# A change to a kernel

A Trainium2 kernel in raw Bass. Each change is traced through the code before it is run; then its result is given, and at the end why.

## The inputs

From the reference program:

~~~python
kernel_name = 'mk_seq_preln_d1_jaxref_r4_d73c2d'
_drawn_inputs = setup_inputs
def setup_inputs(seed: int=0):
    np.random.seed(seed)
    _w = jnp.asarray
    def _L0_attn_setup():
        import jax, jax.numpy as jnp
        import numpy as np
        D_MODEL = 256
        NUM_HEADS = 16
        B, S = (1, 1024)
        key = jax.random.key(seed)
        kx, kq, kk, kv, ko = jax.random.split(key, 5)
        std = (1.0 / D_MODEL) ** 0.5
        def trunc(k):
            return std * jax.random.truncated_normal(k, -3.0, 3.0, (D_MODEL, D_MODEL), dtype=jnp.float32)
        return {'x': jax.random.normal(kx, (B, S, D_MODEL), dtype=jnp.float32), 'W_Q': trunc(kq), 'W_K': trunc(kk), 'W_V': trunc(kv), 'W_O': trunc(ko)}
    _L0_attn_in = _L0_attn_setup()
    def _L0_ffn_setup():
        import jax, jax.numpy as jnp
        import numpy as np
        HIDDEN = 256
        MOE_FF = 128
        SHARED_FF = 704
        NUM_EXPERTS = 16
        TOP_K = 2
        NORM_TOPK = True
        key = jax.random.key(seed)
        ks = jax.random.split(key, 8)
        s = 0.02
        return {'layer_input': jax.random.normal(ks[0], (1, 512, HIDDEN), dtype=jnp.float32), 'gate_w': jax.random.normal(ks[1], (NUM_EXPERTS, HIDDEN), dtype=jnp.float32) * s, 'w_gate_up': jax.random.normal(ks[2], (NUM_EXPERTS, HIDDEN, 2 * MOE_FF), dtype=jnp.float32) * s, 'w_down': jax.random.normal(ks[3], (NUM_EXPERTS, MOE_FF, HIDDEN), dtype=jnp.float32) * s, 'shared_w_gate': jax.random.normal(ks[4], (SHARED_FF, HIDDEN), dtype=jnp.float32) * s, 'shared_w_up': jax.random.normal(ks[5], (SHARED_FF, HIDDEN), dtype=jnp.float32) * s, 'shared_w_down': jax.random.normal(ks[6], (HIDDEN, SHARED_FF), dtype=jnp.float32) * s, 'shared_gate_w': jax.random.normal(ks[7], (1, HIDDEN), dtype=jnp.float32) * s}
    _L0_ffn_in = _L0_ffn_setup()
    _d = {'L0_attn_x': _L0_attn_in['x'], 'L0_attn_W_Q': _L0_attn_in['W_Q'], 'L0_attn_W_K': _L0_attn_in['W_K'], 'L0_attn_W_V': _L0_attn_in['W_V'], 'L0_attn_W_O': _L0_attn_in['W_O'], 'L0_ffn_gate_w': _L0_ffn_in['gate_w'], 'L0_ffn_w_gate_up': _L0_ffn_in['w_gate_up'], 'L0_ffn_w_down': _L0_ffn_in['w_down'], 'L0_ffn_shared_w_gate': _L0_ffn_in['shared_w_gate'], 'L0_ffn_shared_w_up': _L0_ffn_in['shared_w_up'], 'L0_ffn_shared_w_down': _L0_ffn_in['shared_w_down'], 'L0_ffn_shared_gate_w': _L0_ffn_in['shared_gate_w']}
    _x0 = _d['L0_attn_x']
    _d['L0_attn_x'] = jax.random.normal(jax.random.fold_in(jax.random.key(seed), 1), (8, 512, 256), dtype=_x0.dtype)
    del _x0
    return _d
def setup_inputs(seed=0):
    import zlib
    import numpy as np
    out = dict(_drawn_inputs(seed))
    spreads = {}
    factors = {'L0_ffn_gate_w': 7.261,
     'L0_ffn_w_gate_up': 6.734,
     'L0_ffn_w_down': 6.73,
     'L0_ffn_shared_w_gate': 4.117,
     'L0_ffn_shared_w_up': 4.06,
     'L0_ffn_shared_w_down': 4.078,
     'L0_ffn_shared_gate_w': 8.0}
    for name, (base, spread) in spreads.items():
        noise = np.random.default_rng([zlib.crc32(name.encode()), seed]).standard_normal(out[name].shape)
        drawn = base * np.exp(spread * noise) if base else spread * noise
        out[name] = jnp.asarray(drawn.astype(out[name].dtype))
    for name, factor in factors.items():
        out[name] = (out[name] * factor).astype(out[name].dtype)
    return out
~~~

## The kernel

This version passes the check below. Parts that the changes do not touch are left out, as marked.

~~~python
import concourse.bass as bass
from concourse import mybir
from contextlib import ExitStack
P = 128
B, S, D = 8, 512, 256
H, DH = 16, 16
DK = D // P
TB = S // P
NT = B * TB
HU = 8
GH = 4
UNITS = H // HU
# ... lines 13 to 24 left out
BANK = 512
PAIRS = 5
PAIR = 2 * BANK
def block_of(head, kt):
    slot, half = divmod(head, HALVES)
# ... lines 30 to 55 left out
    before, this, after = it >= 1, it < B, it + 1 < B
# ... lines 57 to 84 left out
class Schedule:
    def __init__(self):
# ... lines 87 to 89 left out
        assert len(self.place) == len(self.steps)
# ... lines 91 to 93 left out
        for engine in ("act", "dve"):
            self.totals[engine] = self.sums(lambda kind: EMPTIED_BY.get(kind) == engine)
# ... lines 96 to 116 left out
def is_number(value, *which):
    return isinstance(value, int) and value in which
class Chain:
    def __init__(self, engine, sem):
        self.engine, self.sem, self.n = engine, sem, 0
# ... lines 122 to 124 left out
    def wait(self):
        self.engine.wait_ge(self.sem, self.n)
class Ticks(Chain):
    def __init__(self, engine, sem, tiny):
        super().__init__(engine, sem)
# ... lines 130 to 134 left out
def exact_product(pe, out, stationary, moving, start, stop):
    (s_hi, s_lo), (m_hi, m_lo) = stationary, moving
    pe.matmul(out, s_hi, m_hi, start=start, stop=False)
    pe.matmul(out, s_hi, m_lo, start=False, stop=False)
    return pe.matmul(out, s_lo, m_hi, start=False, stop=stop)
def build_attention(nc, ctx, ident, stacks, projected, w_lo, x, wq, wk, wv, wo, gates, shared_up, shared_down, logits_all, top, index,
# ... lines 141 to 143 left out
    def sb(name, shape, dt):
        return ctx.enter_context(nc.sbuf_tensor(name, shape, dt))
    def ps(name, shape):
        return ctx.enter_context(nc.psum_tensor(name, shape, f32))
    def sem(name):
        return ctx.enter_context(nc.semaphore(name))
    w_hi = sb("w_hi", [P, 4, DK, D], f32r)
# ... lines 151 to 154 left out
    zeros = sb("zeros", [P, D], f32)
    xb = sb("xb", [P, TB, D], f32)
    xn = sb("xn", [P, TB, D], f32)
# ... lines 158 to 171 left out
    assert len(chunks) == 6
    v_aug = [sb(f"v_aug{n}", [P, TB, H, STRIP], f32) for n in range(2)]
    probs = sb("probs", [P, GROUPS, PAIRS * PAIR], f32)
    wstage = probs[:, 0, 0:4 * DK * D].rearrange("p (n k d) -> p n k d", n=4, k=DK)
# ... lines 176 to 180 left out
    o_tok = sb("o_tok", [P, TB, D], f32)
    oT_hi, oT_lo = sb("oT_hi", [P, DK, S], f32r), sb("oT_lo", [P, DK, S], f32r)
    x1 = sb("x1", [P, TB, D], f32)
    xn2 = sb("xn2", [P, TB, D], f32)
# ... lines 185 to 189 left out
    ps_w = ps("ps_w", [P, BANKS, BANK])
# ... lines 191 to 217 left out
    ZERO_DMAS = MOE_TILES // 4
# ... lines 219 to 230 left out
    def _(sp):
# ... lines 232 to 253 left out
        def zero_rows(n):
            if n == 0:
                sp.wait_ge(zeros_made, 1)
            sp.dma_start(xg_dram[n * 4:(n + 1) * 4].rearrange("t p d -> p t d"), zeros[:, :].unsqueeze(1).to_broadcast([P, 4, D])).then_inc(zero_rows_out, 16)
# ... lines 258 to 265 left out
        def body(it):
# ... lines 267 to 270 left out
            if before:
# ... lines 272 to 274 left out
                sp.dma_start(x1[:, :, :], x_v[it - 1]).then_inc(xres_in, 16)
# ... lines 276 to 288 left out
            if before:
                sp.wait_ge(freed["dve"], plan.freed("O", (it - 1, 1))[1])
                sp.dma_start(x1_v[it - 1], x1[:, :, :]).then_inc(x1_out, 16)
# ... lines 292 to 324 left out
    def _(pool):
# ... lines 326 to 328 left out
        def layer_norm(n, source, target, apply=True):
# ... lines 330 to 339 left out
            for t in range(TB):
                out = pool.tensor_scalar(out=target[:, t, :], in0=source[:, t, :], scalar1=mv[:, t, 0:1],
                                         scalar2=rstd[n][:, t:t + 1], op0=ALU.subtract, op1=ALU.mult)
# ... lines 343 to 354 left out
        def norm_x(b):
# ... lines 356 to 358 left out
            layer_norm(0, xb, xn).then_inc(xn_done, 1)
        def norm_x1(b):
# ... lines 361 to 365 left out
            if b < B - 1:
                layer_norm(1, x1, xn2).then_inc(xn2_done, 1)
            else:
                layer_norm(1, x1, xn2, apply=False)
        chain.step(pool.memset(minus_half[:, :], -0.5))
        chain.step(pool.memset(ident[:, :], 0.0))
# ... lines 372 to 374 left out
        for m in (ident, ident16):
# ... lines 376 to 381 left out
        layer_norm(0, xb, xn, apply=False)
# ... lines 383 to 387 left out
        def shared_lower(n):
            _, hi, lo = chunks[n]
            pool.wait_ge(shared_hi, n + 1)
            pool.tensor_tensor(out=lo, in0=stage[:, n % 2, 0:hi.shape[1]], in1=hi.bitcast(f32), op=ALU.subtract).then_inc(shared_lo, 1)
# ... lines 392 to 412 left out
    def _(act):
        def split_weights(n):
            act.wait_ge(weights_in[n], 16)
            for k in range(DK):
                for u in range(UNITS):
                    act.activation(weight_view(w_hi[:, n, k], n, u), weight_source(n, k, u), ACT.Copy).then_inc(w_hi_made, 1)
        def step(kind, which):
# ... lines 420 to 422 left out
            if kind == "xT":
                act.activation(xT_hi[:, which[1], :], bank, ACT.Copy).then_inc(hi_done, 1)
            elif kind == "Q":
                if which[0]:
                    act.wait_ge(stack_out, 16 * WRITES_U * (UNITS * (which[0] - 1) + which[1] + 1))
                act.activation(qk_sb[which[1]][:, 0, 0, :], bank, ACT.Copy, scale=SCALE).then_inc(hi_done, 1)
            elif kind == "K":
                act.activation(qk_sb[which[1]][:, 1, 0, :], bank, ACT.Copy).then_inc(hi_done, 1)
            elif kind == "oTT":
                act.activation(oT_hi[:, which[1], :], bank, ACT.Copy).then_inc(hi_done, 1)
            elif kind == "mT":
# ... lines 434 to 436 left out
                act.activation(max_row[u][:, :], bank[0:HU, :], ACT.Copy).then_inc(freed["act"], 1)
            elif kind == "V":
                b, n = which
                act.activation(v_aug[b % 2][:, 2 * n:2 * n + 2, :, 0:DH], bank.rearrange("p (t h d) -> p t h d", t=2, h=H), ACT.Copy)\
                   .then_inc(freed["act"], 1)
            elif kind == "x2T":
                act.activation(x2T[:, which[1], :], bank, ACT.Copy).then_inc(freed["act"], 1)
            elif kind == "S":
# ... lines 445 to 449 left out
                for half in range(HALVES):
                    act.activation(probs[:, g, p * PAIR + half * BANK:p * PAIR + (half + 1) * BANK],
                                   ps_w[:, plan.bank(kind, which, half), :], ACT.Exp).then_inc(exp_done, 1)
            elif kind == "PV":
# ... lines 454 to 458 left out
                act.activation(o_raw[:, G % 2, :], ps_w[:, plan.bank(kind, which), :], ACT.Copy).then_inc(o_copied, 1)
            elif kind == "W":
                hi = chunks[which][1]
                act.wait_ge(shared_in[which % 2], 16 * (which // 2 + 1))
                act.activation(hi, stage[:, which % 2, 0:hi.shape[1]], ACT.Copy).then_inc(shared_hi, 1)
# ... lines 464 to 469 left out
    def _(dve):
        ticks = Ticks(dve, dve_ticks, lambda: dve.memset(dve_scratch[:, :], 0.0))
        chain = Chain(dve, dve_chain)
        def normalised(n, source, target, done):
            for t in range(TB):
                out = dve.tensor_scalar(out=target[:, t, :], in0=source[:, t, :], scalar1=mean_var[n][:, t, 0:1],
                                        scalar2=rstd[n][:, t:t + 1], op0=ALU.subtract, op1=ALU.mult)
# ... lines 477 to 485 left out
        def lower(kind, which, hi_part, lo_part, scale=1.0):
            dve.wait_ge(hi_done, plan.upto("hi", kind, which))
            dve.scalar_tensor_tensor(out=lo_part, in0=ps_w[:, plan.bank(kind, which), :], scalar=scale,
                                     in1=hi_part.bitcast(f32), op0=ALU.mult, op1=ALU.subtract).then_inc(freed["dve"], 1)
        def step(kind, which):
# ... lines 491 to 508 left out
            elif kind == "oT":
# ... lines 510 to 514 left out
                dve.tensor_tensor(out=o_tok[:, :, head * DH:(head + GH) * DH].rearrange("p t (h d) -> p t h d", h=GH), in0=v[:, :, :, 0:DH],
                                  in1=inverse[:, :, :].unsqueeze(3).to_broadcast([P, TB, GH, DH]), op=ALU.mult).then_inc(freed["dve"], 1)
            elif kind == "O":
# ... lines 518 to 520 left out
                dve.tensor_tensor(out=x1[:, 2 * n:2 * n + 2, :], in0=bank.rearrange("p (t d) -> p t d", t=2),
                                  in1=x1[:, 2 * n:2 * n + 2, :], op=ALU.add).then_inc(freed["dve"], 1)
# ... lines 523 to 525 left out
            elif kind == "moments_x1":
                dve.wait_ge(freed["dve"], plan.freed("O", (which, 1))[1])
                moments(1, x1)
                if which == B - 1:
                    dve.wait_ge(rstd_done, 2)
                    normalised(1, x1, xn2, xn2_done)
# ... lines 532 to 542 left out
        def split_weights(n):
            for k in range(DK):
                for u in range(UNITS):
                    dve.wait_ge(w_hi_made, (n * DK + k) * UNITS + u + 1)
                    dve.tensor_tensor(out=weight_view(w_lo[:, n, k], n, u), in0=weight_source(n, k, u),
                                      in1=weight_view(w_hi[:, n, k], n, u).bitcast(f32), op=ALU.subtract).then_inc(w_lo_made, 1)
# ... lines 549 to 552 left out
        normalised(0, xb, xn, xn_done)
# ... lines 554 to 561 left out
    def _(pe):
# ... lines 563 to 566 left out
        def transposed(kind, which, source):
            out, k = bank_for(kind, which), which[1]
            for t in range(TB):
                made = pe.transpose(out[:, t * P:(t + 1) * P], source[:, t, k * P:(k + 1) * P], ident[:, :])
            made.then_inc(work_ready, 1)
        def project_qk(kind, which):
            out, n, u = bank_for(kind, which), ("Q", "K").index(kind), which[1]
            cols = slice(u * P, (u + 1) * P)
            for k in range(DK):
                made = exact_product(pe, out, (w_hi[:, n, k, cols], w_lo[:, n, k, cols]), (xT_hi[:, k, :], xT_lo[:, k, :]),
                                     start=k == 0, stop=k == DK - 1)
            made.then_inc(work_ready, 1)
        def project_tokens(kind, which, parts, n):
            out = bank_for(kind, which)
            for t in (2 * which[1], 2 * which[1] + 1):
                for k in range(DK):
                    made = exact_product(pe, out[:, (t % 2) * D:(t % 2 + 1) * D], tuple(v[:, k, t * P:(t + 1) * P] for v in parts),
# ... lines 584 to 600 left out
        def score_pair(b, u, g, p):
# ... lines 602 to 604 left out
            for kt in range(TB):
                for hh in range(GH):
                    pair, col, width = block_of(hh, kt)
                    if pair == p:
                        slot, half = divmod(g * GH + hh, HALVES)
# ... lines 610 to 623 left out
        def max_rows(b, u):
            out = bank_for("mT", (b, u))
            pe.wait_ge(freed["dve"], plan.freed("max", (b, u, len(MAX_JOBS) - 1, HALVES - 1))[1])
            for t in range(TB):
                made = pe.transpose(out[0:HU, t * P:(t + 1) * P], neg_max[u][:, t, :], ident[:, :])
            made.then_inc(work_ready, 1)
        def step(kind, which):
            if kind == "xT":
                if which[1] == 0:
                    pe.wait_ge(xn_done, which[0] + 1)
                transposed(kind, which, xn)
# ... lines 635 to 652 left out
            elif kind == "oT":
# ... lines 654 to 656 left out
                for t in range(TB):
                    made = pe.transpose(out[:, t * P:(t + 1) * P], o_raw[:, G % 2, t * P:(t + 1) * P], ident[:, :])
# ... lines 659 to 686 left out
            step(kind, which)
        for part in plan.batches[1:]:
            for kind, which in part:
                step(kind, which)
FF = 704
FT = (FF + P - 1) // P
FF_LAST = FF - (FT - 1) * P
F = 128
EW = DK * 2 * F + D
# ... lines 696 to 702 stand in the diff
SLOTS = MOE_TILES * P
HALF = B // 2
PER = E // HALF
assert PER % 2 == 0 and PER == TB
def ffn_views(stacks, projected, w_lo):
    up_hi, up_lo, down_hi = stacks[:, 0:UP_COLS], stacks[:, UP_COLS:2 * UP_COLS], stacks[:, 2 * UP_COLS:2 * UP_COLS + DOWN_COLS]
    down_lo = w_lo[:, 0:3].rearrange("p n k d -> p (n k d)")
    stage, rows, others = (projected[:, a:b].bitcast(mybir.dt.float32)
                           for a, b in ((0, 2 * EW), (2 * EW, 2 * EW + TB * D), (2 * EW + TB * D, 2 * EW + 2 * TB * D)))
    return ((up_hi, up_lo), (down_hi, down_lo), stage.rearrange("p (two n) -> p two n", two=2),
            rows.rearrange("p (t d) -> p t d", t=TB), others.rearrange("p (t d) -> p t d", t=TB))
def build_ffn(nc, ctx, stacks, projected, w_lo, logits_all, top, index, slots, experts_of_four, weight, gate, x1_dram, xn2_dram, xg_dram, yg_dram, y1_dram,
              ident, experts, out):
    f32, f32r, bf16 = mybir.dt.float32, mybir.dt.float32r, mybir.dt.bfloat16
    ALU, ACT, AX = mybir.AluOpType, mybir.ActivationFunctionType, mybir.AxisListType
    def sb(name, shape, dt=f32):
        return ctx.enter_context(nc.sbuf_tensor(name, shape, dt))
    def sem(name):
        return ctx.enter_context(nc.semaphore(name))
    (up_hi, up_lo), (down_hi, down_lo), stage, xn, x1 = ffn_views(stacks, projected, w_lo)
    ex = sb("ex", [P, E, 2, EW], f32r)
    places, first = {}, 2 * EW + 2 * TB * D
    for name, size in (("iota_e", E), ("iota_t", MOE_TILES), ("index_f", NT * 2), ("args", 2 * NT), ("exps", 2 * NT), ("total", E),
                       ("tiles_f", E), ("tiles_to", E), ("tiles_from", E), ("base", E), ("slot_f", 2 * NT), ("expert_f", MOE_TILES)):
        places[name] = projected[:, first:first + size].bitcast(f32)
        first += size
    iota_e, iota_t, total, tiles_f, tiles_to, tiles_from, base, expert_f = (
        places[n] for n in ("iota_e", "iota_t", "total", "tiles_f", "tiles_to", "tiles_from", "base", "expert_f"))
    index_f = places["index_f"].rearrange("p (t c) -> p t c", c=2)
    args, exps, slot_f = (places[n].rearrange("p (c t) -> p c t", c=2) for n in ("args", "exps", "slot_f"))
    earlier, ones = sb("earlier", [P, P], bf16), sb("ones", [P, P], bf16)
    both, tiles_i = sb("both", [P, NT, E], bf16), sb("tiles_i", [P, E], mybir.dt.int32)
    xT_hi = stacks[:, 2 * UP_COLS + DOWN_COLS:2 * UP_COLS + DOWN_COLS + DK * S].rearrange("p (k t) -> p k t", k=DK)
# ... lines 736 to 748 stand in the diff
    excl, one_col = incl, counted[:, 2]
    rank = counted[:, 3].rearrange("p (t e) -> p t e", t=NT)
    slot_of = rank
    passed = y1[:, :, :].rearrange("p t d -> p (t d)")[:, 0:MOE_TILES // 2 * E].rearrange("p (n e) -> p n e", e=E)
    ps = ctx.enter_context(nc.psum_tensor("ps_f", [P, 8, BANK], f32))
    stage_in, w_hi_done, w_split = [sem("stage_in0"), sem("stage_in1")], sem("w_hi_done"), sem("w_split")
    xn_in, x1_in, x1_left = sem("xn_in"), sem("x1_in_f"), sem("x1_left")
    xT_ready, xT_hi_done, xT_split = sem("xT_ready"), sem("xT_hi_done"), sem("xT_split")
# ... lines 757 to 763 stand in the diff
    m_down, m_y = sem("m_down"), sem("m_y")
    gathered = [sem(f"gathered{n}") for n in range(4)]
    consts_done, consts_raw, args_ready, exps_ready = sem("consts_done"), sem("consts_raw"), sem("args_ready"), sem("exps_ready")
    choices_ready, counts_ready, counts_left = sem("choices_ready"), sem("counts_ready"), sem("counts_left")
    routing_steps, slots_ready, routed, pool_split = sem("routing_steps"), sem("slots_ready"), sem("routed"), sem("pool_split")
    y1_in, first_added, both_added, result_out = sem("y1_in"), sem("first_added"), sem("both_added"), sem("result_out")
    rows = lambda d: d.rearrange("(b t p) d -> b p t d", p=P, t=TB)
    x1_v, xn2_v, y1_v = rows(x1_dram), rows(xn2_dram), rows(y1_dram)
    out_v = out.rearrange("b (t p) d -> b p t d", p=P)
    xg_pairs, yg_pairs = (v.rearrange("(q t) p d -> q p t d", t=2) for v in (xg_dram, yg_dram))
    SCATTERS = 2 * TB * 16
    def item(view, n):
        return view[n] if isinstance(n, int) else view[bass.ds(n, 1)].squeeze(0)
    def two_halves(ahead, first_half, between, second_half):
        for start, half in ((0, first_half), (HALF, second_half)):
            if start:
                between()
# ... lines 781 to 791 stand in the diff
        return P if j < FT - 1 else FF_LAST
    block = ctx.enter_context(nc.Block())
    @block.sync
    def _(sp):
        def load_xn(b):
            sp.dma_start(xn[:, :, :], item(xn2_v, b)).then_inc(xn_in, 16)
        def load_x1(b):
            sp.wait_ge(x1_left, 16 * b)
            sp.dma_start(x1[:, :, :], item(x1_v, b)).then_inc(x1_in, 16)
        def load_next_xn(b, more):
            if more:
                sp.wait_ge(xT_ready, DK * (b + 1))
                load_xn(b + 1)
        def first_half(b, more):
            for i in range(PER):
                e = b * PER + i
                if i == 2:
                    load_next_xn(b, more)
                    load_x1(b)
                if 2 <= e < PER + 2:
                    sp.wait_ge(pool_split, e - 1)
                elif e >= PER + 2:
                    sp.wait_ge(w_split, e - 1 - PER)
# ... lines 815 to 837 stand in the diff
        def second_half(b, more):
            load_x1(b)
            load_next_xn(b, more)
            sp.wait_ge(both_added, 2 * TB * (b - HALF) + TB)
            sp.dma_start(item(out_v, b - HALF), y1[:, :, :]).then_inc(result_out, 16)
            if more:
                sp.wait_ge(result_out, 16 * (b - HALF + 1))
                load_y1(b - HALF + 1)
            sp.wait_ge(both_added, 2 * TB * (b - HALF + 1))
            sp.dma_start(item(out_v, b), x1[:, :, :]).then_inc(x1_left, 16)
# ... lines 848 to 851 left out
    def _(pool):
        xg_rows, yg_rows = (v.rearrange("n p d -> (n p) d") for v in (xg_dram, yg_dram))
        pool.iota(iota_e[:, :], pattern=[[1, E]], base=0, channel_multiplier=0, allow_small_or_imprecise_dtypes=True).then_inc(consts_done, 1)
        pool.iota(iota_t[:, :], pattern=[[1, MOE_TILES]], base=0, channel_multiplier=0, allow_small_or_imprecise_dtypes=True).then_inc(consts_done, 1)
# ... lines 856 to 861 left out
        for e in range(PER):
            pool.wait_ge(w_hi_done, e + 1)
            pool.tensor_tensor(out=expert(e, 1, 0, EW), in0=stage[:, e % 2, :], in1=expert(e, 0, 0, EW).bitcast(f32),
                               op=ALU.subtract).then_inc(pool_split, 1)
        pool.wait_ge(slots_ready, 1)
        for b in range(2):
            pool.dma_start(srow[:, b], xn2_v[b]).then_inc(rows_in[b], 16)
        for n in range(NT):
            b, t = divmod(n, TB)
            if t == 0:
                pool.wait_ge(rows_in[b % 2], 16 * (b // 2 + 1))
            if t == 3 and 1 <= b < B - 1:
                pool.wait_ge(scattered[(b - 1) % 2], SCATTERS * ((b - 1) // 2 + 1))
                pool.dma_start(srow[:, (b - 1) % 2], xn2_v[b + 1]).then_inc(rows_in[(b - 1) % 2], 16)
            for c in range(2):
                pool.indirect_dma_start(out=xg_rows, out_offset=bass.IndirectOffsetOnAxis(ap=slots[:, c, n:n + 1], axis=0),
# ... lines 878 to 884 stand in the diff
            if m >= TB:
                pool.wait_ge(both_added, m - TB + 1)
            for c in range(2):
                pool.indirect_dma_start(out=back[:, m % TB, c, :], out_offset=None, in_=yg_rows,
                                        in_offset=bass.IndirectOffsetOnAxis(ap=slots[:, c, n:n + 1], axis=0)).then_inc(gathered[m % TB], 16)
    @block.scalar
    def _(act):
        def split_xT(b):
            for k in range(DK):
                act.wait_ge(xT_ready, b * DK + (k + 1))
                act.activation(xT_hi[:, k, :], ps[:, k, :], ACT.Copy).then_inc(xT_hi_done, 1)
        def shared(b, more, beside=None):
            for j in range(FT + 1):
                n = b * FT + j
                if j < FT:
                    act.wait_ge(up_ready, n + 1)
                    act.wait_ge(h_done, n - 1 if j else n)
                    act.activation(silu[0:width(j), j % 2, :], ps[0:width(j), 2 + 2 * (j % 2), :], ACT.Silu).then_inc(silu_done, 1)
                if j > 0:
# ... lines 904 to 906 left out
                    act.activation(h_hi[0:width(j - 1), j - 1, :], h[0:width(j - 1), (j - 1) % 2, :], ACT.Copy).then_inc(h_hi_done, 1)
                if beside and 1 <= j <= PER:
                    beside(j - 1)
            if more:
                split_xT(b + 1)
        def first_half(b, more):
            def split_expert(i):
                e = b * PER + i
# ... lines 915 to 951 stand in the diff
        chain = Chain(dve, routing_steps)
        def do(instruction):
            chain.step(instruction)
            chain.wait()
        def exponents():
            dve.tensor_tensor(out=args[:, 0, :], in0=top[:, :, 1], in1=top[:, :, 0], op=ALU.subtract).then_inc(args_ready, 1)
            dve.tensor_scalar(out=args[:, 1, :], in0=logits_all[:, :, E], scalar1=-1.0, scalar2=None, op0=ALU.mult).then_inc(args_ready, 1)
        def choices():
# ... lines 960 to 966 left out
        def weights():
            dve.wait_ge(exps_ready, 1)
            do(dve.tensor_scalar(out=args[:, :, :], in0=exps[:, :, :], scalar1=1.0, scalar2=None, op0=ALU.add))
            do(dve.reciprocal(args[:, :, :], args[:, :, :]))
            chain.step(dve.tensor_copy(weight[:, 0, :], args[:, 0, :]))
            chain.step(dve.tensor_tensor(out=weight[:, 1, :], in0=exps[:, 0, :], in1=args[:, 0, :], op=ALU.mult))
            chain.step(dve.tensor_copy(gate[:, :], args[:, 1, :]))
        def places_in_expert():
            dve.wait_ge(counts_ready, 1)
            chain.step(dve.tensor_copy(rank, ps[:, RANK_BANK, :].rearrange("p (t e) -> p t e", t=NT)))
            dve.tensor_copy(counts, ps[:, COUNT_BANK, :].rearrange("p (t e) -> p e t", t=NT)).then_inc(counts_left, 1)
            dve.wait_ge(counts_left, 1)
            chain.wait()
        def sums():
            flat = lambda v: v.rearrange("p e t -> p (e t)")
            do(dve.tensor_tensor_scan(flat(incl), one_col, flat(counts), 0.0, ALU.mult, ALU.add))
            do(dve.tensor_tensor(out=excl, in0=incl, in1=counts, op=ALU.subtract))
        def tiles_of_experts():
# ... lines 985 to 988 left out
            do(dve.tensor_tensor_scan(tiles_to[:, :], one_col[:, 0:E], tiles_f[:, :], 0.0, ALU.mult, ALU.add))
            do(dve.tensor_tensor(out=tiles_from[:, :], in0=tiles_to[:, :], in1=tiles_f[:, :], op=ALU.subtract))
            do(dve.scalar_tensor_tensor(out=base[:, :], in0=tiles_from[:, :], scalar=float(P), in1=excl[:, :, 0], op0=ALU.mult, op1=ALU.subtract))
# ... lines 992 to 994 left out
        def chosen_slots():
            for c in range(2):
                chain.step(dve.tensor_tensor(out=hot[:, c], in0=hot[:, c], in1=slot_of, op=ALU.mult))
# ... lines 998 to 1002 left out
        def experts_of_tiles():
            some = MOE_TILES // 2
# ... lines 1005 to 1010 left out
            for n in range(1, 4):
                do(dve.scalar_tensor_tensor(out=four[:, :, 0], in0=four[:, :, n], scalar=float(E ** n), in1=four[:, :, 0], op0=ALU.mult, op1=ALU.add))
            dve.tensor_copy(experts_of_four[:, 0:TILE_PAIRS:2], four[:, :, 0]).then_inc(routed, 1)
        def split_xT(b):
            for k in range(DK):
                dve.wait_ge(xT_hi_done, b * DK + (k + 1))
                dve.tensor_tensor(out=xT_lo[:, k, :], in0=ps[:, k, :], in1=xT_hi[:, k, :].bitcast(f32), op=ALU.subtract).then_inc(xT_split, 1)
# ... lines 1018 to 1030 left out
        def shared(b, more, beside):
            for j in range(FT + 1):
                n = b * FT + j
                if j < FT:
# ... lines 1035 to 1037 left out
                    up = ps[:, 3 + 2 * (j % 2), :] if j < FT - 1 else ps[FF_LAST:P, 2 + 2 * (j % 2), :]
                    dve.tensor_tensor(out=h[0:width(j), j % 2, :], in0=up, in1=silu[0:width(j), j % 2, :], op=ALU.mult).then_inc(h_done, 1)
                if j > 0:
                    dve.wait_ge(h_hi_done, n)
                    dve.tensor_tensor(out=h_lo[0:width(j - 1), j - 1, :], in0=h[0:width(j - 1), (j - 1) % 2, :],
                                      in1=h_hi[0:width(j - 1), j - 1, :].bitcast(f32), op=ALU.subtract).then_inc(h_split, 1)
# ... lines 1044 to 1049 left out
            if more:
                split_xT(b + 1)
            dve.wait_ge(x1_in, 16 * (b + 1))
            for t in range(TB):
                dve.wait_ge(down_ready, b * 2 + (t // 2 + 1))
                dve.scalar_tensor_tensor(out=x1[:, t, :], in0=ps[:, 6 + t // 2, (t % 2) * D:(t % 2 + 1) * D],
                                         scalar=gate[:, bass.ds(b * TB + t, 1)], in1=x1[:, t, :], op0=ALU.mult, op1=ALU.add).then_inc(y_done, 1)
        def add_rows(c, t, n, buffer, done):
            dve.scalar_tensor_tensor(out=buffer[:, t, :], in0=back[:, t, c, :], scalar=weight[:, c, bass.ds(n, 1)],
                                     in1=buffer[:, t, :], op0=ALU.mult, op1=ALU.add).then_inc(done, 1)
# ... lines 1060 to 1062 left out
        def add_second(m, t, n, buffer):
            dve.wait_ge(first_added, m + 1)
            add_rows(1, t, n, buffer, both_added)
        def first_half(b, more):
            def split_expert(i):
                e = b * PER + i
                if e < PER:
                    return
                dve.wait_ge(w_hi_done, e + 1)
# ... lines 1072 to 1100 stand in the diff
                if t == 0:
                    dve.wait_ge(y1_in, 16 * (old + 1))
                add_first(old * 2 * TB + t, t, old * TB + t, y1)
                add_second(old * 2 * TB + t, t, old * TB + t, y1)
            shared(b, more, add_old)
            dve.wait_ge(y_done, TB * (b + 1))
            m = (b - HALF) * 2 * TB + TB
            for t in range(TB):
                add_first(m + t, t, b * TB + t, x1)
            for t in range(TB):
                add_second(m + t, t, b * TB + t, x1)
# ... lines 1112 to 1115 left out
    def _(pe):
        def transpose_xn(b):
            if not is_number(b, 0):
                pe.wait_ge(xn_in, 16 * b)
            pe.wait_ge(xT_split, b * DK)
            for k in range(DK):
                for t in range(TB):
                    last = pe.transpose(ps[:, k, t * P:(t + 1) * P], xn[:, t, k * P:(k + 1) * P], ident[:, :])
                last.then_inc(xT_ready, 1)
        def ranks():
# ... lines 1126 to 1128 left out
            pe.matmul(ps[:, RANK_BANK, :], earlier[:, :], flat, start=True, stop=True)
            pe.matmul(ps[:, COUNT_BANK, :], ones[:, :], flat, start=True, stop=True).then_inc(counts_ready, 1)
        def shared(b, more):
            pe.wait_ge(xT_split, (b + 1) * DK)
            for j in range(FT):
                pe.wait_ge(h_done, b * FT + max(j - 1, 0))
                for i in range(2 if j < FT - 1 else 1):
                    col = (2 * j + i) * P
                    for k in range(DK):
                        at = slice(k * 2 * FF + col, k * 2 * FF + col + P)
                        last = exact_product(pe, ps[:, 2 + 2 * (j % 2) + i, :], (up_hi[:, at], up_lo[:, at]), (xT_hi[:, k, :], xT_lo[:, k, :]),
                                             start=k == 0, stop=k == DK - 1)
                last.then_inc(up_ready, 1)
# ... lines 1142 to 1146 left out
            if more:
                transpose_xn(b + 1)
            pe.wait_ge(y_done, b * TB)
            for j in range(FT):
                pe.wait_ge(h_split, b * FT + j + 1)
                for t in range(TB):
                    last = exact_product(pe, ps[:, 6 + t // 2, (t % 2) * D:(t % 2 + 1) * D],
                                         tuple(v[0:width(j), j, t * P:(t + 1) * P] for v in (h_hi, h_lo)),
                                         tuple(v[0:width(j), j * D:(j + 1) * D] for v in (down_hi, down_lo)),
                                         start=j == 0 and t % 2 == 0, stop=j == FT - 1 and t % 2 == 1)
                    if j == FT - 1 and t % 2:
                        last.then_inc(down_ready, 1)
# ... lines 1159 to 1206 stand in the diff
                transpose_x(par, par)
            pe.wait_ge(h_done, HALF * FT)
            pe.wait_ge(y_done, HALF * TB)
# ... lines 1210 to 1216 stand in the diff
            pe.wait_ge(m_y, TILE_PAIRS)
        two_halves(transpose_xn, shared, tiles, shared)
def block_program(nc, x, wq, wk, wv, wo, gates, shared_up, shared_down, experts, out):
    f32, i32 = mybir.dt.float32, mybir.dt.int32
    dram = lambda name, shape: nc.dram_tensor(name, shape, f32).ap()
    x1_dram, xn2_dram, y1_dram = (dram(n, [B * S, D]) for n in ("x1_dram", "xn2_dram", "y1_dram"))
    qk_dram = dram("qk_dram", [UNITS, 2, P, SLOTS_U, S])
    xg_dram, yg_dram = (dram(n, [MOE_TILES, P, D]) for n in ("xg_dram", "yg_dram"))
    with ExitStack() as whole:
        sb = lambda name, shape, dt: whole.enter_context(nc.sbuf_tensor(name, shape, dt))
        logits_all = sb("logits_all", [P, NT, LOGITS], f32)
        slots, experts_of_four = sb("slots", [P, 2, NT], i32), sb("experts_of_four", [P, TILE_PAIRS], i32)
        weight, gate = sb("weight", [P, 2, NT], f32), sb("gate", [P, NT], f32)
        ident = sb("ident", [P, P], f32)
        top, index = sb("top", [P, NT, 8], f32), sb("index", [P, NT, 8], mybir.dt.uint32)
        stacks, projected = sb("stacks", [P, 2 * UNITS * SLOTS_U * S], mybir.dt.float32r), sb("projected", [P, UNITS * 4 * S], mybir.dt.float32r)
        w_lo = sb("w_lo", [P, 4, DK, D], mybir.dt.float32r)
        with ExitStack() as ctx:
            build_attention(nc, ctx, ident, stacks, projected, w_lo, x, wq, wk, wv, wo, gates, shared_up, shared_down, logits_all, top, index,
                            qk_dram, x1_dram, xn2_dram, xg_dram)
        with ExitStack() as ctx:
            build_ffn(nc, ctx, stacks, projected, w_lo, logits_all, top, index, slots, experts_of_four, weight, gate, x1_dram, xn2_dram, xg_dram, yg_dram, y1_dram,
                      ident, experts, out)
def kernel(L0_attn_x, L0_attn_W_Q, L0_attn_W_K, L0_attn_W_V, L0_attn_W_O, L0_ffn_gate_w, L0_ffn_w_gate_up, L0_ffn_w_down,
# ... lines 1241 to 1252 left out
    down = np.zeros((FT * P, D), np.float32)
    down[:FF] = np.asarray(L0_ffn_shared_w_down).T
    shared_down = np.ascontiguousarray(down.reshape(FT, P, D).transpose(1, 0, 2)).reshape(P, -1)
    gate_up = np.asarray(L0_ffn_w_gate_up).reshape(E, DK, P, 2 * F).transpose(0, 2, 1, 3).reshape(E, P, -1)
# ... lines 1257 to 1260 left out
    args = [nc.dram_tensor(n, a.shape, mybir.dt.from_np(a.dtype), kind="ExternalInput").ap() for n, a in arrays.items()]
    out = nc.dram_tensor("out", (B, S, D), mybir.dt.float32, kind="ExternalOutput").ap()
    block_program(nc, *args, out)
    result = run_bass_kernel_spmd(nc, [arrays], core_ids=[0])
    return result.results[0]["out"]
~~~

## The check

Each version is built for the chip and then run in the instruction-level simulator with its race detector on. The run must end, and the outputs must be finite and agree with the reference within bounds. A version can fail by a data race, a semaphore race, a deadlock, NaN or inf, wrong values, a read of memory that it has not written, or a refusal by the build. The simulator fills memory that was never written with NaN and refuses most reads of bytes that still belong to an earlier tile.

## Change 1, to the kernel above

~~~diff
--- before.py
+++ after.py
@@ -696,7 +696,10 @@
 UP_COLS, DOWN_COLS = DK * 2 * FF, FT * D
 MOE_TILES = (2 * B * S + E * (P - 1)) // P
 MOE_TILES += -MOE_TILES % 4
+MOE_TILES += -MOE_TILES % 8
 TILE_PAIRS = MOE_TILES // 2
+FOUR = 4
+assert TILE_PAIRS % FOUR == 0
 X_BANK, UP_BANK, H_BANK, Y_BANK = 0, 2, 4, 6
 RANK_BANK, COUNT_BANK = 6, 7
 RANK_READ = 4
@@ -736,13 +739,14 @@
     xT_lo = sb("xT_lo_f", [P, DK, S], f32r)
     silu, h = sb("silu", [P, 2, S]), sb("h", [P, 2, S])
     h_hi, h_lo = sb("h_hi", [P, FT, S], f32r), sb("h_lo", [P, FT, S], f32r)
-    xg, y_e = (v.rearrange("p (two t) d -> p two t d", two=2) for v in (xn[:, :, :], x1[:, :, :]))
     xgT_hi, xgT_lo = xT_hi, xT_lo
     hT_hi, hT_lo = (v[:, 0:2, 0:2 * P] for v in (h_hi, h_lo))
     silu_e, h_e = (v[:, :, 0:2 * F].rearrange("p two (t f) -> p two t f", t=2) for v in (silu, h))
     srow = sb("srow", [P, 2, TB, D])
     back = srow[:, :, :, :].rearrange("p a (t c) d -> p (a t) c d", c=2)
     y1 = sb("y1", [P, TB, D])
+    xg = srow[:, :, :, :].rearrange("p a (two t) d -> p (a two) t d", two=2)
+    y_e = [v[:, 2 * n:2 * n + 2, :] for v in (x1, y1) for n in range(2)]
     hot = y1[:, :, :].rearrange("p t d -> p (t d)").rearrange("p (c t e) -> p c t e", c=2, t=NT)
     counted = srow[:, :, :, :].rearrange("p a t d -> p (a t d)").rearrange("p (n c) -> p n c", n=4)
     counts, incl = (counted[:, n].rearrange("p (e t) -> p e t", e=E) for n in range(2))
@@ -757,7 +761,7 @@
     up_ready, silu_done, h_done, h_hi_done, h_split = (sem(n) for n in ("up_ready", "silu_done", "h_done", "h_hi_done", "h_split"))
     down_ready, y_done = sem("down_ready"), sem("y_done")
     rows_in, scattered = [sem("rows_in0"), sem("rows_in1")], [sem("scattered0"), sem("scattered1")]
-    moe_in, moe_out = [sem("moe_in0"), sem("moe_in1")], [sem("moe_out0"), sem("moe_out1")]
+    moe_in, moe_out = ([sem(f"moe_{name}{n}") for n in range(FOUR)] for name in ("in", "out"))
     m_xT, m_xT_hi, m_xT_split = sem("m_xT"), sem("m_xT_hi"), sem("m_xT_split")
     m_up, m_silu, m_h = sem("m_up"), sem("m_silu"), sem("m_h")
     m_hT, m_hT_hi, m_hT_split = sem("m_hT"), sem("m_hT_hi"), sem("m_hT_split")
@@ -781,11 +785,11 @@
             ahead(start)
             for b in range(start, start + HALF):
                 half(b, b < start + HALF - 1)
-    def pairs_loop(engine, two_pairs):
-        two_pairs(0, True)
-        with engine.Fori(2, TILE_PAIRS - 3, 2) as q:
-            two_pairs(q, True)
-        two_pairs(TILE_PAIRS - 2, False)
+    def fours_loop(engine, four_pairs):
+        four_pairs(0, True)
+        with engine.Fori(FOUR, TILE_PAIRS - 2 * FOUR + 1, FOUR) as q:
+            four_pairs(q, True)
+        four_pairs(TILE_PAIRS - FOUR, False)
     def expert(e, part, lo, hi):
         return ex[:, e, part, lo:hi] if isinstance(e, int) else ex[:, bass.ds(e, 1), part, lo:hi].rearrange("p o n -> p (o n)")
     def width(j):
@@ -815,23 +819,29 @@
                 sp.dma_start(stage[:, i % 2, :], item(experts, e)).then_inc(stage_in[i % 2], 16)
             sp.wait_ge(y_done, TB * (b + 1))
             sp.dma_start(item(y1_v, b), x1[:, :, :]).then_inc(x1_left, 16)
-        def load_pair(q, par):
-            if not is_number(q, 0, 1):
-                sp.wait_ge(m_xT, q - 1)
-            sp.dma_start(xg[:, par], item(xg_pairs, q)).then_inc(moe_in[par], 16)
-        def two_pairs(q, more):
-            if more:
-                load_pair(q + 2, 0)
-                load_pair(q + 3, 1)
+        def load_pair(q, n):
+            if not (isinstance(q, int) and q < FOUR):
+                sp.wait_ge(m_xT, q - (FOUR - 1))
+            sp.dma_start(xg[:, n], item(xg_pairs, q)).then_inc(moe_in[n], 16)
+        def store_pair(q, n):
+            sp.wait_ge(m_y, q + 1)
+            sp.dma_start(item(yg_pairs, q), y_e[n]).then_inc(moe_out[n], 16)
+        def four_pairs(q, more):
+            for n in range(FOUR):
+                if more:
+                    load_pair(q + FOUR + n, n)
+                if n >= 1:
+                    store_pair(q + n - 1, n - 1)
+            store_pair(q + FOUR - 1, FOUR - 1)
         def tiles():
             for par in range(2):
                 sp.wait_ge(scattered[par], SCATTERS * HALF)
-                load_pair(par, par)
-            pairs_loop(sp, two_pairs)
-            sp.wait_ge(m_xT, TILE_PAIRS)
+            for n in range(FOUR):
+                load_pair(n, n)
+            fours_loop(sp, four_pairs)
             load_xn(HALF)
-            for par in range(2):
-                sp.wait_ge(moe_out[par], 8 * TILE_PAIRS)
+            for n in range(FOUR):
+                sp.wait_ge(moe_out[n], 4 * TILE_PAIRS)
             load_y1(0)
         def load_y1(b):
             sp.dma_start(y1[:, :, :], item(y1_v, b)).then_inc(y1_in, 16)
@@ -878,7 +888,9 @@
                                         in_=srow[:, b % 2, t, :], in_offset=None).then_inc(scattered[b % 2], 16)
         for par in range(2):
             pool.wait_ge(scattered[par], SCATTERS * HALF)
-            pool.wait_ge(moe_out[par], 8 * TILE_PAIRS)
+        for n in range(FOUR):
+            pool.wait_ge(moe_out[n], 4 * TILE_PAIRS)
+        pool.wait_ge(m_xT, TILE_PAIRS)
         for m in range(NT):
             pair, r = divmod(m, 2 * TB)
             n = pair * TB + r if r < TB else (pair + HALF) * TB + r - TB
@@ -915,37 +927,46 @@
                 act.wait_ge(stage_in[i % 2], 8 * (e - i % 2) + 16)
                 act.activation(expert(e, 0, 0, EW), stage[:, i % 2, :], ACT.Copy).then_inc(w_hi_done, 1)
             shared(b, more, split_expert)
-        def split_x(q, par):
+        def split_x(q, n):
             act.wait_ge(m_xT, q + 1)
-            act.activation(xgT_hi[:, par, :], ps[:, X_BANK + par, :], ACT.Copy).then_inc(m_xT_hi, 1)
-        def two_pairs(q, more):
-            for par in range(2):
-                act.wait_ge(m_up, q + par + 1)
-                if not is_number(q, 0):
-                    act.wait_ge(m_h, q + par - 1)
-                act.activation(silu_e[:, par], ps[:, UP_BANK + par, :].rearrange("p (t f) -> p t f", t=2)[:, :, 0:F], ACT.Silu)\
-                   .then_inc(m_silu, 1)
-                if more and par == 0:
-                    split_x(q + 2, 0)
-            for par in range(2):
-                act.wait_ge(m_hT, q + par + 1)
-                act.activation(hT_hi[:, par, :], ps[:, H_BANK + par, 0:2 * P], ACT.Copy).then_inc(m_hT_hi, 1)
+            act.activation(xgT_hi[:, n % 2, :], ps[:, X_BANK + n % 2, :], ACT.Copy).then_inc(m_xT_hi, 1)
+        def silu_pair(q, n):
+            act.wait_ge(m_up, q + 1)
+            if not is_number(q, 0, 1):
+                act.wait_ge(m_h, q - 1)
+            act.activation(silu_e[:, n % 2], ps[:, UP_BANK + n % 2, :].rearrange("p (t f) -> p t f", t=2)[:, :, 0:F], ACT.Silu).then_inc(m_silu, 1)
+        def split_h(q, n):
+            act.wait_ge(m_hT, q + 1)
+            act.activation(hT_hi[:, n % 2, :], ps[:, H_BANK + n % 2, 0:2 * P], ACT.Copy).then_inc(m_hT_hi, 1)
+        def result(q, n):
+            act.wait_ge(m_down, q + 1)
+            if not (isinstance(q, int) and q < FOUR):
+                act.wait_ge(moe_out[n], 4 * (q - n))
+            act.activation(y_e[n], ps[:, Y_BANK + n % 2, :].rearrange("p (t d) -> p t d", t=2), ACT.Copy).then_inc(m_y, 1)
+        def four_pairs(q, more):
+            silu_pair(q, 0)
+            split_x(q + 2, 2)
+            silu_pair(q + 1, 1)
+            split_h(q, 0)
+            split_x(q + 3, 3)
+            silu_pair(q + 2, 2)
+            split_h(q + 1, 1)
+            result(q, 0)
+            silu_pair(q + 3, 3)
+            split_h(q + 2, 2)
+            result(q + 1, 1)
+            split_h(q + 3, 3)
             if more:
-                split_x(q + 3, 1)
-            for par in range(2):
-                act.wait_ge(m_down, q + par + 1)
-                if not is_number(q, 0):
-                    act.wait_ge(moe_out[par], 8 * q)
-                act.activation(y_e[:, par], ps[:, Y_BANK + par, :].rearrange("p (t d) -> p t d", t=2), ACT.Copy).then_inc(m_y, 1)
-                act.wait_ge(m_y, q + par + 1)
-                act.dma_start(item(yg_pairs, q + par), y_e[:, par]).then_inc(moe_out[par], 16)
+                split_x(q + 4, 0)
+            result(q + 2, 2)
+            if more:
+                split_x(q + 5, 1)
+            result(q + 3, 3)
         def tiles():
             act.wait_ge(x1_left, 16 * HALF)
             for par in range(2):
                 split_x(par, par)
-            pairs_loop(act, two_pairs)
-        act.wait_ge(args_ready, 2)
-        act.activation(exps[:, :, :], args[:, :, :], ACT.Exp).then_inc(exps_ready, 1)
+            fours_loop(act, four_pairs)
         two_halves(split_xT, first_half, tiles, shared)
     @block.vector
     def _(dve):
@@ -1072,29 +1093,38 @@
                 dve.tensor_tensor(out=expert(e, 1, 0, EW), in0=stage[:, i % 2, :], in1=expert(e, 0, 0, EW).bitcast(f32),
                                   op=ALU.subtract).then_inc(w_split, 1)
             shared(b, more, split_expert)
-        def split_x(q, par):
+        def lower_x(q, n):
             dve.wait_ge(m_xT_hi, q + 1)
-            dve.tensor_tensor(out=xgT_lo[:, par, :], in0=ps[:, X_BANK + par, :], in1=xgT_hi[:, par, :].bitcast(f32), op=ALU.subtract)\
+            dve.tensor_tensor(out=xgT_lo[:, n % 2, :], in0=ps[:, X_BANK + n % 2, :], in1=xgT_hi[:, n % 2, :].bitcast(f32), op=ALU.subtract)\
                .then_inc(m_xT_split, 1)
-        def two_pairs(q, more):
-            for par in range(2):
-                dve.wait_ge(m_silu, q + par + 1)
-                if not is_number(q, 0):
-                    dve.wait_ge(m_hT, q + par - 1)
-                dve.tensor_tensor(out=h_e[:, par], in0=ps[:, UP_BANK + par, :].rearrange("p (t f) -> p t f", t=2)[:, :, F:2 * F],
-                                  in1=silu_e[:, par], op=ALU.mult).then_inc(m_h, 1)
-                if more and par == 0:
-                    split_x(q + 2, 0)
-            for par in range(2):
-                dve.wait_ge(m_hT_hi, q + par + 1)
-                dve.tensor_tensor(out=hT_lo[:, par, :], in0=ps[:, H_BANK + par, 0:2 * P], in1=hT_hi[:, par, :].bitcast(f32),
-                                  op=ALU.subtract).then_inc(m_hT_split, 1)
+        def product(q, n):
+            dve.wait_ge(m_silu, q + 1)
+            if not is_number(q, 0, 1):
+                dve.wait_ge(m_hT, q - 1)
+            dve.tensor_tensor(out=h_e[:, n % 2], in0=ps[:, UP_BANK + n % 2, :].rearrange("p (t f) -> p t f", t=2)[:, :, F:2 * F],
+                              in1=silu_e[:, n % 2], op=ALU.mult).then_inc(m_h, 1)
+        def lower_h(q, n):
+            dve.wait_ge(m_hT_hi, q + 1)
+            dve.tensor_tensor(out=hT_lo[:, n % 2, :], in0=ps[:, H_BANK + n % 2, 0:2 * P], in1=hT_hi[:, n % 2, :].bitcast(f32),
+                              op=ALU.subtract).then_inc(m_hT_split, 1)
+        def four_pairs(q, more):
+            product(q, 0)
+            lower_x(q + 2, 2)
+            product(q + 1, 1)
+            lower_h(q, 0)
+            lower_x(q + 3, 3)
+            product(q + 2, 2)
+            lower_h(q + 1, 1)
+            product(q + 3, 3)
+            lower_h(q + 2, 2)
+            lower_h(q + 3, 3)
             if more:
-                split_x(q + 3, 1)
+                lower_x(q + 4, 0)
+                lower_x(q + 5, 1)
         def tiles():
             for par in range(2):
-                split_x(par, par)
-            pairs_loop(dve, two_pairs)
+                lower_x(par, par)
+            fours_loop(dve, four_pairs)
         def second_half(b, more):
             old = b - HALF
             def add_old(t):
@@ -1159,48 +1189,61 @@
         def experts_of(q):
             four = pe.value_load(experts_of_four[0:1, bass.ds(q, 1)], min_val=0, max_val=E ** 4 - 1)
             return [[four % E, (four // E) % E], [(four // E ** 2) % E, four // E ** 3]]
-        def transpose_x(q, par):
-            pe.wait_ge(moe_in[par], 8 * (q - par) + 16)
+        def transpose_x(q, n):
+            if isinstance(q, int):
+                pe.wait_ge(moe_in[n], 16 * (q // FOUR + 1))
+            else:
+                pe.wait_ge(moe_in[n], 4 * (q - n) + 16)
             if not is_number(q, 0, 1):
                 pe.wait_ge(m_xT_split, q - 1)
-            for n in range(2 * DK):
-                t, k = divmod(n, DK)
-                last = pe.transpose(ps[:, X_BANK + par, n * P:(n + 1) * P], xg[:, par, t, k * P:(k + 1) * P], ident[:, :])
+            for i in range(2 * DK):
+                t, k = divmod(i, DK)
+                last = pe.transpose(ps[:, X_BANK + n % 2, i * P:(i + 1) * P], xg[:, n, t, k * P:(k + 1) * P], ident[:, :])
             last.then_inc(m_xT, 1)
-        def gate_and_up(q, par, chosen):
+        def gate_and_up(q, n, chosen):
             pe.wait_ge(m_xT_split, q + 1)
-            for n in range(2 * DK):
-                t, k = divmod(n, DK)
-                last = exact_product(pe, ps[:, UP_BANK + par, t * 2 * F:(t + 1) * 2 * F],
-                                     tuple(v[:, par, n * P:(n + 1) * P] for v in (xgT_hi, xgT_lo)),
+            for i in range(2 * DK):
+                t, k = divmod(i, DK)
+                last = exact_product(pe, ps[:, UP_BANK + n % 2, t * 2 * F:(t + 1) * 2 * F],
+                                     tuple(v[:, n % 2, i * P:(i + 1) * P] for v in (xgT_hi, xgT_lo)),
                                      tuple(expert(chosen[t], part, k * 2 * F, (k + 1) * 2 * F) for part in range(2)),
                                      start=k == 0, stop=k == DK - 1)
             last.then_inc(m_up, 1)
-        def transpose_h(q, par):
+        def transpose_h(q, n):
             pe.wait_ge(m_h, q + 1)
             for t in range(2):
-                last = pe.transpose(ps[:, H_BANK + par, t * P:(t + 1) * P], h_e[:, par, t, :], ident[:, :])
+                last = pe.transpose(ps[:, H_BANK + n % 2, t * P:(t + 1) * P], h_e[:, n % 2, t, :], ident[:, :])
             last.then_inc(m_hT, 1)
-        def project_down(q, par, chosen):
+        def project_down(q, n, chosen):
             pe.wait_ge(m_hT_split, q + 1)
             if not is_number(q, 0, 1):
                 pe.wait_ge(m_y, q - 1)
             for t in range(2):
-                last = exact_product(pe, ps[:, Y_BANK + par, t * D:(t + 1) * D], tuple(v[:, par, t * P:(t + 1) * P] for v in (hT_hi, hT_lo)),
+                last = exact_product(pe, ps[:, Y_BANK + n % 2, t * D:(t + 1) * D],
+                                     tuple(v[:, n % 2, t * P:(t + 1) * P] for v in (hT_hi, hT_lo)),
                                      tuple(expert(chosen[t], part, DK * 2 * F, EW) for part in range(2)), start=True, stop=True)
             last.then_inc(m_down, 1)
-        def two_pairs(q, more):
+        def four_pairs(q, more):
+            chosen = experts_of(q)
+            gate_and_up(q, 0, chosen[0])
+            transpose_x(q + 2, 2)
+            gate_and_up(q + 1, 1, chosen[1])
+            transpose_h(q, 0)
+            transpose_x(q + 3, 3)
+            others = experts_of(q + 2)
+            gate_and_up(q + 2, 2, others[0])
+            transpose_h(q + 1, 1)
+            project_down(q, 0, chosen[0])
+            gate_and_up(q + 3, 3, others[1])
+            transpose_h(q + 2, 2)
+            project_down(q + 1, 1, chosen[1])
+            transpose_h(q + 3, 3)
             if more:
-                transpose_x(q + 2, 0)
-            chosen = experts_of(q)
-            for par in range(2):
-                gate_and_up(q + par, par, chosen[par])
-            transpose_h(q, 0)
+                transpose_x(q + 4, 0)
+            project_down(q + 2, 2, others[0])
             if more:
-                transpose_x(q + 3, 1)
-            transpose_h(q + 1, 1)
-            for par in range(2):
-                project_down(q + par, par, chosen[par])
+                transpose_x(q + 5, 1)
+            project_down(q + 3, 3, others[1])
         def tiles():
             pe.wait_ge(xT_split, HALF * DK)
             for par in range(2):
@@ -1210,7 +1253,7 @@
             pe.wait_ge(pool_split, PER)
             pe.wait_ge(w_split, E - PER)
             pe.wait_ge(routed, 1)
-            pairs_loop(pe, two_pairs)
+            fours_loop(pe, four_pairs)
             pe.wait_ge(m_xT_split, TILE_PAIRS)
             pe.wait_ge(m_h, TILE_PAIRS)
             pe.wait_ge(m_hT_split, TILE_PAIRS)
~~~

### Trace

1. The hunks, in order.
 - 696: `MOE_TILES` rounded to 8, `FOUR = 4`, an assert.
 - 736: `xg` moves from `xn` to `srow`, four slots; `y_e` moves to halves of `x1` and `y1`.
 - 757: four `moe_in` and four `moe_out` semaphores.
 - 781: `fours_loop` replaces `pairs_loop`.
 - 815: SP loads and now stores pairs; final waits on `moe_out[0..3]`.
 - 878: Pool waits on four `moe_out` and on `m_xT`.
 - 915: ACT's MoE body split into `silu_pair`, `split_h`, `result`; the DMA store leaves ACT; two lines with `args_ready` and `exps_ready` go.
 - 1072: DVE body reordered as `product`, `lower_x`, `lower_h`.
 - 1159 and 1210: PE body reordered, four pairs per trip, banks by `n % 2`.

2. Constants. 2*8*512 + 16*127 = 10224, with E = 16 experts; divided by 128 this is 79, rounded to 80. `-80 % 8` is 0, so it stays 80. `TILE_PAIRS` = 40, and 40 % 4 = 0. No buffer grows. The loop gives q = 0, then `Fori(4, 33, 4)`: 4..32, then 36 with `more` False. Pairs 0..39 are each covered once.

3. New views. `srow` is [P, 2, 4, 256]; `(two t)` splits 4 into 2x2, so `xg` is [P, 4, 2, 256], in step with `item(xg_pairs, q)` of [P, 2, D]. `y_e[n]` is [P, 2, 256] each, written by ACT from PSUM into fp32 SBUF and read by a DMA on SP. All are legal operands.

4. Is `srow` free when `xg` loads? The scatters read it; SP waits `scattered[par] >= SCATTERS * HALF` for both halves before the four loads. Scattered data also lies in `xg_dram` by then. Afterwards gathers write `back`, the same bytes: Pool now waits `m_xT >= 40`, which counts every transpose that reads `xg`. That line closes the access.

5. Semaphore numbers for loads. Pair 0..3 each bring 16 on their own semaphore. PE at int q = 4 waits 16*(4//4+1) = 32, two loads of slot 0. In the loop at q = 4, `transpose_x(q + 4, 0)` has index 8: 4*8+16 = 48, three loads. `transpose_x(q + 2, 2)` has index 6: 4*(6-2)+16 = 32, two loads. Last, pair 39, slot 3: 16*10 = 160. Slot reuse: `load_pair(4, 0)` waits `m_xT >= 1`, pair 0 transposed. At most one DMA per slot is open, because the reload follows the transpose that waited for the earlier one.

6. Stores. `store_pair(q)` waits `m_y >= q + 1`. ACT's `result` at pair 4 waits `moe_out[0] >= 16`, pair 8 waits 32; pair 39 waits 4*36 = 144, nine stores. Totals are 4*40 = 160, ten stores, as both SP and Pool wait. `x1` is free by `act.wait_ge(x1_left, 16 * HALF)`. The `y1` half held routing scratch; PE passes `pe.wait_ge(routed, 1)` before its loop, and `result` waits on `m_down` behind it. `load_y1(0)` stands after all `moe_out` waits.

7. Can SP's interleaving block PE? In trip q, SP runs load q+4, load q+5, store q, load q+6, store q+1, load q+7, stores q+2 and q+3. The first two waits are `m_xT >= q+1` and `q+2`, met before the trip. PE needs loads q+4 and q+5 in this trip; neither stands behind a store of this trip. Load q+6 stands behind store q, whose `m_y` needs of PE nothing past `project_down(q)`, and of SP only earlier loads and stores. No cycle.

8. PSUM banks with the new order. UP bank 0: `gate_and_up(q + 2)` comes after `transpose_h(q, 0)`, which waited `m_h >= q + 1`, so the DVE product has read the bank. H bank 0: `transpose_h(q + 2)` comes after `project_down(q)`, which waited `m_hT_split >= q + 1`. X bank: `m_xT_split >= q' - 1`. Y bank: `m_y >= q' - 1`. Each pair of engines is ordered per bank, as the Trainium skill's PSUM page asks.

9. SBUF halves. `split_x(q + 2, 2)` rewrites `xgT_hi[0]` after `silu_pair(q, 0)` waited `m_up >= q + 1`. `split_h(q + 2, 2)` rewrites `hT_hi[0]` after `result(q, 0)` waited `m_down >= q + 1`; `split_h(q + 3, 3)` follows `result(q + 1, 1)`. On DVE, `lower_h` follows `m_hT_hi`, behind the same ACT waits. `product(q + 2)` waits `m_hT >= q + 1`. `silu_pair(q + 2)` waits `m_h >= q + 1`. All closed.

10. `xn` is no longer touched in the MoE phase. `load_xn(HALF)` comes after SP waited for `m_xT` values, and PE reaches its first `transpose_x` only after `transpose_xn(3)` in program order; PE matmuls complete in program order by the skill's TensorE page. Closed.

11. The removed pair of lines on ACT:
`act.wait_ge(args_ready, 2)` and `act.activation(exps[:, :, :], args[:, :, :], ACT.Exp).then_inc(exps_ready, 1)`.
They stood at the level of the ACT block, before `two_halves`, not inside `tiles`. Is the Exp issued elsewhere now? The new ACT text has `fours_loop(act, four_pairs)` and then at once `two_halves(split_xT, first_half, tiles, shared)`. None of `silu_pair`, `split_h`, `result`, `split_expert` names `exps`. In ACT's block only 904 to 906 are unseen, in `shared` under `if j > 0:` before the `h_hi` copy, a place run for every j above 0 of every b.

12. Who needs it? `weights()` on DVE begins `dve.wait_ge(exps_ready, 1)` and then reads `exps`. `exponents()` still raises `args_ready` twice, now for nobody printed. The call of `weights()` falls in left-out DVE lines, but `weight` and `gate` have no other printed writer, and `shared` reads `gate[:, ...]` as its scalar in the first batch, so the routing must run it. With no increment, `exps_ready` stays 0 and 1 is never reached.

13. What follows. DVE stops in `weights()`. PE then waits for `h_done`, `y_done` or `routed`, ACT for `h_done`, SP for `y_done`. Wherever the call stands, it must precede `gate`'s first use, hence precedes the MoE tiles.

14. Weighing. The reordered pipeline closes at every examined place. The lost Exp leaves a wait with no producer, met on every schedule and before the MoE phase begins, so it precedes anything that the new loop could show. The forecast is a hang on `exps_ready`.

Verdict before the run: it deadlocks (chance of passing: 3 in 100).

### Result

The version deadlocked.

~~~text
DeadlockException: Deadlock detected!
simulate(): machine quiescent with 41 timeline(s) still parked — deadlock:
  core 0 I-7613: parked on SemWait { wait: SyncWait { sync_type: semaphore, id: 159, ant_name: Some("y_done"), wait_mode: sem_ge_imm, wait_value: Some(4), wait_reg: None }, receive_overhead_ns: 0 }
  core 0 I-8034: parked on SemWait { wait: SyncWait { sync_type: semaphore, id: 168, ant_name: Some("moe_out0"), wait_mode: sem_ge_imm, wait_value: Some(160), wait_reg: None }, receive_overhead_ns: 8 }
  core 0 I-8306: parked on SemWait { wait: SyncWait { sync_type: semaphore, id: 153, ant_name: Some("up_ready"), wait_mode: sem_ge_imm, wait_value: Some(7), wait_reg: None }, receive_overhead_ns: 4 }
  core 0 I-8792: parked on SemWait { wait: SyncWait { sync_type: semaphore, id: 190, ant_name: Some("exps_ready"), wait_mode: sem_ge_imm, wait_value: Some(1), wait_reg: None }, receive_overhead_ns: 7 }
[cut]
~~~

## Trying a fix

Steps 11 and 12 found it: DVE is parked in `weights()` on `exps_ready` >= 1, with no Exp left to raise it. ACT's `up_ready` 7, SP's `y_done` 4 and Pool's `moe_out0` 160 follow; the message is cut. Both lines return before ACT's `two_halves`.

~~~diff
--- before.py
+++ after.py
@@ -968,4 +968,6 @@
                 split_x(par, par)
             fours_loop(act, four_pairs)
+        act.wait_ge(args_ready, 2)
+        act.activation(exps[:, :, :], args[:, :, :], ACT.Exp).then_inc(exps_ready, 1)
         two_halves(split_xT, first_half, tiles, shared)
     @block.vector
~~~

The two lines return at block level, so ACT runs Exp once after both `args_ready` increments and raises `exps_ready` to 1, as in the passing version. No count or buffer changes. The risk is a fault in the four-pair loop, which the hang kept from running: bank order, the `moe_in` and `moe_out` counts up to 160, and the reuse of `srow`, `x1` and `y1` all close when recounted, so a pass is likely. Chance of passing: 90 in 100.

The patched version passed the check.

The run confirms that the two lines were the missing ones and that the four-pair loop behind the hang ends with values within bounds; the patched version was not run on a chip. The patch cures the fault: it restores the producer of `exps` and adds no order that the passing kernel lacked. The four-pair loop, its slots and its semaphores all stay. No other printed wait has lost its increment.

## Why change 1 failed

The rule comes from the code: a semaphore wait passes only if increments that can be reached bring the semaphore to its count. Before the change the Exp stood once in ACT's block, outside the loop, and paired the `args_ready` wait with the `exps_ready` increment. A chip would hang too (not run), since the Trainium skill's page on debugging hangs names unsatisfiable semaphore waits as a cause.

The trace in hindsight. The forecast was right, and by the real cause. Steps 11 and 12 decided it.

Step 13 is false in "ACT for `h_done`": the message shows a wait for `up_ready` at 7, which is n + 1 with n = 6, ACT's wait at b = 1, j = 0. Its list for PE, "`h_done`, `y_done` or `routed`", most likely does not fit either. ACT's wait puts PE before the end of the first up projection of b = 1. The same step leaves out Pool, which is parked on `moe_out0` at 160.

Steps 12 and 13 rest on left-out DVE lines for the call of `weights()`; I-8792, parked on `exps_ready`, settles that it is reached. The patched version keeps the four-pair pipeline unchanged, so its pass bears out steps 3 to 10 as far as the check tests them.

To carry over. When an engine's loop body is rewritten, look in the removed lines for one-off instructions beside the loop, and for each removed `then_inc` check that the increments left can still meet every wait left on that semaphore.
